# A change to a kernel

A Trainium2 kernel in Tile for eight cores. Each change is traced through the code before it is run; then its result is given, and at the end why.

## The inputs

From the reference program:

~~~python
kernel_name = 'mk_adj_ffn_d1_adj_r2_957d17'
_drawn_inputs = setup_float32
def setup_float32(seed: int=0):
    np.random.seed(seed)
    _w = jnp.asarray
    def _rec_inputs():
        import jax
        import jax.numpy as jnp
        _gk = jax.random.key(0)
        x = -0.0002928 + 1 * jax.random.normal(jax.random.fold_in(_gk, 1), (4096, 256), jnp.float32)
        _a = jax.random.bernoulli(jax.random.fold_in(_gk, 2), 0.000488281, (4096, 4096))
        _a = jnp.logical_or(_a, jnp.swapaxes(_a, -1, -2))
        _a = jnp.logical_or(_a, jnp.eye(4096, dtype=bool))
        _af = _a.astype(jnp.float32)
        _af = _af * jax.random.uniform(jax.random.fold_in(_gk, 3), (4096, 4096), jnp.float32, 0.05, 5.41998)
        adj = _af
        return (x, adj)
    x, adj = _rec_inputs()
    def _L0_gnn_setup():
        import jax, jax.numpy as jnp
        import numpy as np
        N = 4096
        D = 256
        EPS = 1e-12
        key = jax.random.key(0)
        k1, k2 = jax.random.split(key)
        cur = jax.random.normal(k1, (N, D), dtype=jnp.float32)
        incidence_m = jax.random.normal(k2, (N, N), dtype=jnp.float32)
        return {'cur': cur, 'incidence_m': incidence_m}
    _L0_gnn_all = _L0_gnn_setup()
    _L0_gnn_in = {k: v for k, v in _L0_gnn_all.items() if k in ()}
    del _L0_gnn_all
    def _L0_ffn_setup():
        import jax, jax.numpy as jnp
        import numpy as np
        D_MODEL = 256
        DFF = 1024
        E = 8
        K = 2
        B, N = (2, 1024)
        key = jax.random.key(0)
        ks = jax.random.split(key, 6)
        x = jax.random.normal(ks[0], (B, N, D_MODEL), dtype=jnp.float32)
        router_w = jax.random.normal(ks[1], (E, D_MODEL), dtype=jnp.float32) * 0.01
        lim1 = float(np.sqrt(6.0 / (D_MODEL + DFF)))
        w1_all = jax.random.uniform(ks[2], (E, DFF, D_MODEL), minval=-lim1, maxval=lim1, dtype=jnp.float32)
        w2_all = jax.random.uniform(ks[3], (E, D_MODEL, DFF), minval=-lim1, maxval=lim1, dtype=jnp.float32)
        b1_all = jax.random.normal(ks[4], (E, DFF), dtype=jnp.float32) * 0.01
        b2_all = jax.random.normal(ks[5], (E, D_MODEL), dtype=jnp.float32) * 0.01
        return {'x': x, 'router_w': router_w, 'w1_all': w1_all, 'b1_all': b1_all, 'w2_all': w2_all, 'b2_all': b2_all}
    _L0_ffn_all = _L0_ffn_setup()
    _L0_ffn_in = {k: v for k, v in _L0_ffn_all.items() if k in ('router_w', 'w1_all', 'b1_all', 'w2_all', 'b2_all')}
    del _L0_ffn_all
    return {'x': x, 'adj': adj, 'L0_ffn_router_w': _L0_ffn_in['router_w'], 'L0_ffn_w1_all': _L0_ffn_in['w1_all'], 'L0_ffn_b1_all': _L0_ffn_in['b1_all'], 'L0_ffn_w2_all': _L0_ffn_in['w2_all'], 'L0_ffn_b2_all': _L0_ffn_in['b2_all']}
def setup_float32(seed=0):
    import zlib
    import numpy as np
    out = dict(_drawn_inputs(seed))
    spreads = {}
    factors = {'L0_ffn_b1_all': 8.0, 'L0_ffn_b2_all': 8.0}
    for name, (base, spread) in spreads.items():
        noise = np.random.default_rng([zlib.crc32(name.encode()), seed]).standard_normal(out[name].shape)
        drawn = base * np.exp(spread * noise) if base else spread * noise
        out[name] = jnp.asarray(drawn.astype(out[name].dtype))
    for name, factor in factors.items():
        out[name] = (out[name] * factor).astype(out[name].dtype)
    return out
def setup_inputs():
    return {k: jnp.asarray(v).astype(jnp.bfloat16) for k, v in setup_float32(0).items()}
~~~

## The kernel

This version passes the check below.

~~~python
from concourse import mybir, bass
from concourse.libnrt import PhysicalAddress, logical_to_physical_core_id
from concourse.replica_groups import get_dma_mask_from_physical
from concourse.mybir import AluOpType as A, ActivationFunctionType as F, EngineType as ET
N_CORES = 8
GROUPS = [list(range(N_CORES))]
BF = mybir.dt.bfloat16
F32 = mybir.dt.float32
F16 = mybir.dt.float16
I32 = mybir.dt.int32
U32 = mybir.dt.uint32
AX = mybir.AxisListType.X
def input_shard_spec():
    c = ("core_a", "core_b", "hbm")
    return {
        "x": (c, None),
        "adj": (c, None),
        "L0_ffn_w1_all": (None, c, None),
        "L0_ffn_w2_all": (None, c, None),
    }
def kernel(tc, ins, outs):
    nc = tc.nc
    V, S, G, T = nc.vector, nc.scalar, nc.gpsimd, nc.tensor
    x, adj, rw = ins["x"], ins["adj"], ins["L0_ffn_router_w"]
    w1, b1, w2, b2 = (ins["L0_ffn_" + n] for n in ("w1_all", "b1_all", "w2_all", "b2_all"))
    out = outs[0]
    with tc.sbuf_pool(name="main", bufs=1) as P, \
            tc.manual_schedule(engines={ET.PE, ET.Activation, ET.DVE, ET.SP}):
        x_sb = P.tile([128, 2, 2, 256], BF, name="x_sb")
        xv = x[:, :].rearrange("(b p q) d -> b p (q d)", b=2, p=128, q=2)
        for b in range(2):
            nc.sync.dma_start(out=x_sb[:, b, :, :].rearrange("p q d -> p (q d)"), in_=xv[b])
        xt = x_sb[:].rearrange("p b q d -> p (b q) d")
        rwn = P.tile([8, 256], BF, name="rwn")
        nc.sync.dma_start(out=rwn[:], in_=rw[:, :])
        pid = nc.sync.partition_id()
        idf = P.tile([128, 128], F32, name="idf")
        idb = P.tile([128, 128], BF, name="idb")
        su = P.tile([128, 128], BF, name="su")
        ones = P.tile([128, 128], BF, name="ones")
        eps = P.tile([128, 1], F32, name="eps")
        V.memset(eps[:], 1e-5)
        dume = P.tile([128, 1], F32, name="dume")
        S.activation(dume[:], eps[:], F.Sqrt)
        V.memset(ones[:], 1.0)
        G.memset(idf[:], 1.0)
        G.affine_select(idf[:], idf[:], pattern=[[-1, 128]], base=0, channel_multiplier=1,
                        compare_op=A.is_equal, fill=0.0)
        iota_i = P.tile([128, 1024], I32, name="iota_i")
        iota_h = P.tile([128, 1024], F16, name="iota_h")
        iota8 = P.tile([128, 8], F32, name="iota8")
        sid_i = P.tile([128, 8], I32, name="sid_i")
        sid = P.tile([128, 8], F32, name="sid")
        W = 274
        cur_m = P.tile([128, 4, W], BF, name="cur_m")
        V.memset(cur_m[:, :, 256:W], 1.0)
        V.tensor_copy(idb[:], idf[:])
        st1 = P.tile([128, 4, 6], F32, name="st1")
        mv1 = P.tile([128, 4, 2], F32, name="mv1")
        r1 = P.tile([128, 4], F32, name="r1")
        sd1 = P.tile([128, 4], F32, name="sd1")
        xr = P.tile([128, 4, 8], F32, name="xr")
        with tc.psum_pool(name="pps", bufs=1) as PP:
            xT = P.tile([128, 4, 2, 128], BF, name="xT")
            for h in range(2):
                xp = PP.tile([128, 2, 2, 128], BF, name="xp", bufs=2)
                for t in range(2):
                    for k in range(2):
                        T.transpose(xp[:, t, k, :], xt[:, 2 * h + t, k * 128:(k + 1) * 128], idb[:])
                S.copy(xT[:, 2 * h:2 * h + 2, :, :], xp[:])
            rwT = P.tile([128, 2, 8], BF, name="rwT")
            rp = PP.tile([128, 2, 8], BF, name="rp")
            for k in range(2):
                T.transpose(rp[:, k, :], rwn[:, k * 128:(k + 1) * 128], idb[0:8, 0:8])
            S.copy(rwT[:], rp[:])
            xq = PP.tile([128, 5, 8], F32, name="xq")
            for k in range(2):
                T.matmul(xq[:, 4, :], lhsT=ones[:], rhs=rwT[:, k, :], start=k == 0, stop=k == 1)
            for t in range(4):
                for k in range(2):
                    T.matmul(xq[:, t, :], lhsT=xT[:, t, k, :], rhs=rwT[:, k, :], start=k == 0, stop=k == 1)
            nmr = P.tile([128, 4], F32, name="nmr")
            ms = P.tile([128, 4, 8], F32, name="ms")
            xrr = P.tile([128, 4, 8], F32, name="xrr")
            xqs = P.tile([128, 5, 8], F32, name="xqs")
            for t in range(4):
                V.bn_stats(st1[:, t, :], xt[:, t, :])
            for t in range(4):
                V.bn_aggr(mv1[:, t, :], st1[:, t, :])
            S.activation(sd1[:], mv1[:, :, 1], F.Sqrt, bias=eps[:])
            S.copy(xqs[:], xq[:])
            V.reciprocal(r1[:], sd1[:])
            V.scalar_tensor_tensor(nmr[:], mv1[:, :, 0], -1.0, r1[:], op0=A.mult, op1=A.mult)
            for t in (0, 1):
                S.activation(cur_m[:, t, 0:256], xt[:, t, :], F.Identity, scale=r1[:, t:t + 1], bias=nmr[:, t:t + 1])
            V.tensor_tensor(ms[:], mv1[:, :, 0:1].to_broadcast([128, 4, 8]),
                            xqs[:, 4, :].unsqueeze(1).to_broadcast([128, 4, 8]), op=A.mult)
            V.tensor_scalar(cur_m[:, 2, 0:256], xt[:, 2, :], mv1[:, 2, 0:1], r1[:, 2:3], op0=A.subtract, op1=A.mult)
            V.tensor_tensor(xr[:], xqs[:, 0:4, :], ms[:], op=A.subtract)
            V.tensor_scalar(cur_m[:, 3, 0:256], xt[:, 3, :], mv1[:, 3, 0:1], r1[:, 3:4], op0=A.subtract, op1=A.mult)
            V.tensor_tensor(xrr[:], xr[:], r1[:].unsqueeze(2).to_broadcast([128, 4, 8]), op=A.mult)
            V.tensor_copy(cur_m[:, :, 257:265], xrr[:])
            V.tensor_tensor(cur_m[:, :, 265:273], xrr[:], cur_m[:, :, 257:265], op=A.subtract)
        cur = P.tile([128, 8, 4, W], BF, name="cur")
        wmine = P.tile([128, 8, 512], BF, name="wmine")
        wall = [P.tile([128, 8, 512], BF, name="wall%d" % e) for e in range(8)]
        with tc.collective(replica_groups=GROUPS, shared_outs=[cur[:]], sems=1, stream="cur") as cc:
            inc = cc.remote_dma_broadcast_einops(
                cur[:].rearrange("p r t f -> p r (t f)"), cur_m[:].rearrange("p t f -> p (t f)"),
                remote_sem=cc.sems[0], repeat="R p f -> S p R f")
            cc.wait_inc(cc.sems[0], inc, acquire=[cur[:]])
        G.affine_select(su[:], ones[:], pattern=[[1, 128]], base=0, channel_multiplier=-1,
                        compare_op=A.is_gt, fill=0.0)
        G.iota(iota_i[:], pattern=[[1, 1024]], base=0, channel_multiplier=0)
        G.tensor_copy(iota_h[:], iota_i[:])
        G.tensor_copy(iota8[:], iota_i[:, 0:8])
        G.iota(sid_i[:], pattern=[[128, 8]], base=0, channel_multiplier=1)
        G.tensor_copy(sid[:], sid_i[:])
        xc = P.tile([128, 2, 1536], BF, name="xc")
        ytmp = [P.tile([128, 2, 512], BF, name="ytmp%d" % i) for i in range(2)]
        G.memset(xc[:, :, 1024:1536], 0.0)
        for i in range(2):
            G.memset(ytmp[i][:], 0.0)
        bT = P.tile([128, 80], F32, name="bT")
        x2 = P.tile([128, 4, 256], F32, name="x2")
        xln = P.tile([128, 4, 256], BF, name="xln")
        m12 = P.tile([128, 2, 4, 8], F32, name="m12")
        mr = P.tile([128, 2, 4, 8], BF, name="mr")
        tv = P.tile([128, 4, 8], F32, name="tv")
        ti = P.tile([128, 4, 8], U32, name="ti")
        tf = P.tile([128, 4, 2], F32, name="tf")
        rs2 = P.tile([128, 4], F32, name="rs2")
        gts = P.tile([128, 4, 8], BF, name="gts")
        s01 = P.tile([128, 2, 4], F32, name="s01")
        cch = P.tile([128, 3, 4], F32, name="cch")
        offs = P.tile([128, 8], F32, name="offs")
        offi = P.tile([1, 16], I32, name="offi")
        with tc.sbuf_pool(name="gnn", bufs=1) as Q, tc.psum_pool(name="gps", bufs=1) as PG:
            adj_sb = [None] * 4
            adj_v = adj[:, :].rearrange("(b p q) j -> b q p j", b=2, p=128, q=2)
            def load_adj(t, cs=(0, 1)):
                if adj_sb[t] is None:
                    adj_sb[t] = Q.tile([128, 4096], BF, name="adj", bufs=3)
                return [nc.sync.dma_start(out=adj_sb[t][:, c * 2048:(c + 1) * 2048],
                                          in_=adj_v[t // 2, t % 2, :, c * 2048:(c + 1) * 2048]) for c in cs]
            w1n = Q.tile([128, 8, 256], BF, name="w1n")
            w2n = Q.tile([128, 2, 1024], BF, name="w2n")
            bn = Q.tile([80, 128], BF, name="bn")
            mk = [Q.tile([128, 4096], BF, name="mk", bufs=2) for t in range(4)]
            inc = [Q.tile([128, 4096], BF, name="inc", bufs=2) for t in range(4)]
            cn = [Q.tile([128, 2], F32, name="cn%d" % t) for t in range(4)]
            sc = [Q.tile([128, 1], F32, name="sc%d" % t) for t in range(4)]
            incT = [None] * 4
            ag = [None] * 4
            x2T = [None] * 4
            CW = 1024
            def cnt(t, c):
                sl = slice(c * 2048, (c + 1) * 2048)
                r = V.tensor_scalar(mk[t][:, sl], adj_sb[t][:, sl], 0.0, 1e-24 if c == 0 else cn[t][:, 0:1],
                                    op0=A.is_gt, op1=A.add, accum_out=cn[t][:, c:c + 1])
                if c == 1:
                    S.activation(sc[t][:], cn[t][:, 1:2], F.Sqrt)
                return r
            def scale(t, c):
                sl = slice(c * CW, (c + 1) * CW)
                if c % 2 == 0:
                    V.tensor_scalar(inc[t][:, sl], adj_sb[t][:, sl], sc[t][:], None, op0=A.mult)
                else:
                    S.activation(inc[t][:, sl], adj_sb[t][:, sl], F.Copy, scale=sc[t][:])
            def add(t, c):
                sl = slice(c * CW, (c + 1) * CW)
                V.tensor_tensor(inc[t][:, sl], inc[t][:, sl], mk[t][:, sl], op=A.add)
            def tr(t, c):
                if c == 0:
                    incT[t] = Q.tile([128, 16, 128, 2], BF, name="incT", bufs=2)
                sl = slice(c * CW, (c + 1) * CW)
                pt = PG.tile([128, 512], F32, name="pt", bufs=3)
                incf = inc[t][:, sl].bitcast(F32)
                for k in range(4):
                    T.transpose(pt[:, k * 128:(k + 1) * 128], incf[:, k * 128:(k + 1) * 128], idf[:])
                return pt
            def ev(t, c, pt):
                S.copy(incT[t][:, c * 4:(c + 1) * 4, :, :].rearrange("p k i q -> p (k i q)").bitcast(F32), pt[:])
            def mm(t, c):
                if c == 0:
                    ag[t] = PG.tile([128, 512], F32, name="ag", bufs=2)
                for n in range(8 * c, 8 * c + 8):
                    k, q = n // 2, n % 2
                    T.matmul(ag[t][:, 0:273], lhsT=incT[t][:, k, :, q],
                             rhs=cur[:, k // 2, (k % 2) * 2 + q, 0:273], start=n == 0, stop=n == 31)
            lgs = [None] * 4
            st2 = [None] * 4
            def ra(t):
                rd = Q.tile([128, 1], F32, name="rd", bufs=2)
                lg = Q.tile([128, 8], F32, name="lg", bufs=2)
                V.reciprocal(rd[:], ag[t][:, 256:257])
                V.scalar_tensor_tensor(lg[:], ag[t][:, 257:265], rd[:], xr[:, t, :], op0=A.mult, op1=A.add)
                V.scalar_tensor_tensor(x2[:, t, :], ag[t][:, 0:256], rd[:], xt[:, t, :], op0=A.mult, op1=A.add)
                V.scalar_tensor_tensor(lg[:], ag[t][:, 265:273], rd[:], lg[:], op0=A.mult, op1=A.add)
                lgs[t] = lg
            def rb(t):
                st = Q.tile([128, 6], F32, name="st2", bufs=2)
                mv = Q.tile([128, 2], F32, name="mv2", bufs=2)
                sd = Q.tile([128, 1], F32, name="sd2", bufs=2)
                V.bn_stats(st[:], x2[:, t, :])
                V.max(tv[:, t, :], lgs[t][:])
                V.bn_aggr(mv[:], st[:])
                V.max_index(ti[:, t, :], tv[:, t, :], lgs[t][:])
                S.activation(sd[:], mv[:, 1:2], F.Sqrt, bias=eps[:])
                st2[t] = (mv, sd)
            def rc_(t):
                mv, sd = st2[t]
                V.reciprocal(rs2[:, t:t + 1], sd[:])
                V.tensor_scalar(xln[:, t, :], x2[:, t, :], mv[:, 0:1], rs2[:, t:t + 1], op0=A.subtract, op1=A.mult)
            def bias_t():
                bp = PG.tile([128, 80], BF, name="bp", tag="sm", bufs=3)
                T.transpose(bp[:], bn[:], idb[0:80, 0:80])
                S.copy(bT[:], bp[:])
            def wtr(i, eng):
                wp = PG.tile([128, 1024], BF, name="wp", tag="sm", bufs=3)
                if i < 4:
                    for e in range(2):
                        for k in range(2):
                            T.transpose(wp[:, (2 * e + k) * 128:(2 * e + k + 1) * 128],
                                        w1n[:, 2 * i + e, k * 128:(k + 1) * 128], idb[:])
                    eng(wmine[:, 2 * i:2 * i + 2, :].rearrange("p e (f k two) -> p e k two f", k=2, two=2)[:, :, :, 0, :],
                        wp[:, 0:512].rearrange("p (e k f) -> p e k f", e=2, k=2))
                else:
                    g = i - 4
                    for k in range(8):
                        T.transpose(wp[:, k * 128:(k + 1) * 128], w2n[:, g, k * 128:(k + 1) * 128], idb[:])
                    eng(wmine[:, 4 * g:4 * g + 4, :].rearrange("p e (d k two) -> p e k two d", k=8, two=2)[:, :, :, 1, :],
                        wp[:].rearrange("p (k e d) -> p e k d", k=8, e=4))
            load_adj(0)
            load_adj(1, (0,))
            cl = cnt(0, 0)
            cnt(0, 1)
            late = load_adj(1, (1,))
            load_adj(2)
            nc.sync.dma_start(out=w1n[:], in_=w1[:, :, :].rearrange("e f d -> f e d"))
            nc.sync.dma_start(out=w2n[:], in_=w2[:, :, :].rearrange("(g e) d f -> (e d) g f", g=2))
            load_adj(3)
            nc.sync.dma_start(out=bn[0:64, :], in_=b1[:, :].rearrange("e (r f) -> (e r) f", f=128))
            nc.sync.dma_start(out=bn[64:80, :], in_=b2[:, :].rearrange("e (k f) -> (e k) f", f=128))
            tc.add_manual_dep(late[0].ins, cl.ins.name,
                              mybir.DependencyInfo(mybir.DependencyClass.Sync, mybir.DependencyReason.DATA),
                              reason="let the broadcast of cur go first")
            def front(t, h0=None, h1=None, h2=None, h3=None):
                scale(t, 1)
                scale(t, 3)
                scale(t, 0)
                add(t, 0)
                ev(t, 0, tr(t, 0))
                if h0:
                    h0()
                scale(t, 2)
                if t < 3:
                    cnt(t + 1, 0)
                add(t, 1)
                ev(t, 1, tr(t, 1))
                if h1:
                    h1()
                add(t, 2)
                ev(t, 2, tr(t, 2))
                if h2:
                    h2()
                add(t, 3)
                if t < 3:
                    cnt(t + 1, 1)
                ev(t, 3, tr(t, 3))
                if h3:
                    h3()
            def seq(*fs):
                def f():
                    for g in fs:
                        g()
                return f
            def M(t, c):
                return lambda: mm(t, c)
            def wt():
                with tc.collective(replica_groups=GROUPS, shared_outs=[w[:] for w in wall], sems=8,
                                   stream="w") as cc:
                    for e in range(8):
                        inc_ = cc.remote_dma_broadcast_einops(wall[e][:], wmine[:, e, :], remote_sem=cc.sems[e],
                                                              repeat="R p f -> S p R f")
                    for e in range(8):
                        cc.wait_inc(cc.sems[e], inc_, acquire=[wall[e][:]])
            wu = PG.tile([128, 128], F32, name="wu", tag="ag", bufs=2)
            def warm(n):
                return lambda: [T.matmul(wu[:], lhsT=ones[:], rhs=ones[:], start=True, stop=True) for _ in range(n)]
            def W_(i):
                return lambda: wtr(i, S.copy)
            def R(t):
                return lambda: ra(t)
            def RB(t):
                return lambda: rb(t)
            def RC(t):
                return lambda: rc_(t)
            front(0, warm(6), warm(6), warm(6), warm(6))
            mm(0, 0)
            mm(0, 1)
            mm(0, 2)
            front(1, M(0, 3), M(1, 0), seq(R(0), M(1, 1)), seq(RB(0), M(1, 2)))
            front(2, seq(RC(0), M(1, 3)), M(2, 0), seq(R(1), M(2, 1)), seq(RB(1), M(2, 2)))
            front(3, seq(RC(1), M(2, 3), W_(0)), seq(M(3, 0), W_(1)), seq(R(2), M(3, 1), W_(2)),
                  seq(RB(2), M(3, 2), W_(3)))
            RC(2)()
            mm(3, 3)
            wtr(4, S.copy)
            wtr(5, S.copy)
            wt()
            bias_t()
            wu2 = PG.tile([128, 128], F32, name="wu2", tag="pt", bufs=3)
            def warm2(n):
                for _ in range(n):
                    T.matmul(wu2[:], lhsT=ones[:], rhs=ones[:], start=True, stop=True)
            warm2(20)
            ra(3)
            rb(3)
            dum2 = Q.tile([128, 1], F32, name="dum2")
            S.activation(dum2[:], eps[:], F.Exp)
            i8 = iota8[:].unsqueeze(1).to_broadcast([128, 4, 8])
            V.tensor_copy(tf[:], ti[:, :, 0:2])
            rgt = Q.tile([128, 2, 4, 8], F32, name="rgt")
            for j in range(2):
                V.tensor_tensor(m12[:, j, :, :], i8, tf[:, :, j:j + 1].to_broadcast([128, 4, 8]), op=A.is_equal)
                V.tensor_tensor(rgt[:, j, :, :], i8, tf[:, :, j:j + 1].to_broadcast([128, 4, 8]), op=A.is_gt)
            V.tensor_tensor(mr[:, 0, :, :], m12[:, 0, :, :], m12[:, 1, :, :], op=A.add)
            V.tensor_tensor(mr[:, 1, :, :], rgt[:, 0, :, :], rgt[:, 1, :, :], op=A.add)
            tot = PG.tile([128, 2, 8], F32, name="tot", tag="sm", bufs=3)
            for t in range(4):
                T.matmul(tot[:], lhsT=ones[:], rhs=mr[:, :, t, :], start=t == 0, stop=t == 3)
            so = PG.tile([128, 4, 8], F32, name="so", tag="sm", bufs=3)
            T.matmul(so[:], lhsT=su[:], rhs=mr[:, 0, :, :], start=True, stop=False)
            for t in range(3):
                T.matmul(so[:, t + 1:4, :], lhsT=ones[:],
                         rhs=mr[:, 0, t, :].unsqueeze(1).to_broadcast([128, 3 - t, 8]), start=False, stop=False)
            for t in range(4):
                T.matmul(so[:], lhsT=ones[:], rhs=mr[:, 1, t, :].unsqueeze(1).to_broadcast([128, 4, 8]),
                         start=False, stop=t == 3)
            warm2(26)
            V.tensor_scalar(offi[0:1, 0:8], tot[0:1, 0, :], 1.0, None, op0=A.max)
            V.tensor_copy(offi[0:1, 8:16], tot[0:1, 1, :])
            jk = Q.tile([128, 2, 4, 8], F32, name="jk")
            V.tensor_tensor(jk[:], m12[:], so[:].unsqueeze(1).to_broadcast([128, 2, 4, 8]), op=A.mult)
            V.reduce_sum(s01[:], jk[:], axis=AX)
            V.tensor_tensor(cch[:, 2, :], s01[:, 0, :], s01[:, 1, :], op=A.add)
            V.tensor_tensor(cch[:, 1, :], s01[:, 0, :], s01[:, 1, :], op=A.subtract)
            S.activation(cch[:, 0, :], cch[:, 2, :], F.Copy, scale=-0.5)
            S.activation(cch[:, 1, :], cch[:, 1, :], F.Abs, scale=0.5)
            rc_(3)
            V.tensor_copy(offs[:], tot[:, 1, :])
        with tc.sbuf_pool(name="ffn", bufs=1) as Q:
            yT = Q.tile([128, 2, 1536], BF, name="yT")
            Pc = [Q.tile([128, 1024], BF, name="Pc%d" % t) for t in range(4)]
            PT = [Q.tile([128, 512], BF, name="PT%d" % s) for s in range(8)]
            gsl = Q.tile([128, 8], F32, name="gsl")
            o = [Q.tile([128, 256], BF, name="o%d" % b) for b in range(4)]
            oall = [Q.tile([128, 7, 256], BF, name="oall%d" % b) for b in range(4)]
            with tc.psum_pool(name="fps", bufs=1) as PF:
                gx = {}
                for h in range(2):
                    hs = slice(h * 512, (h + 1) * 512)
                    for t in (1, 2, 3):
                        ab = Q.tile([128, 512], F16, name="ab", bufs=6)
                        S.activation(ab[:], iota_h[:, hs], F.Abs, bias=cch[:, 0, t:t + 1])
                        gx[h, t] = ab
                    pb = Q.tile([128, 512], BF, name="pb", bufs=2)
                    V.tensor_scalar(Pc[0][:, hs], iota_h[:, hs], s01[:, 0, 0:1], None, op0=A.is_equal)
                    V.tensor_scalar(pb[:], iota_h[:, hs], s01[:, 1, 0:1], None, op0=A.is_equal)
                    V.tensor_tensor(Pc[0][:, hs], Pc[0][:, hs], pb[:], op=A.add)
                    for t in (1, 2, 3):
                        V.tensor_scalar(Pc[t][:, hs], gx[h, t][:], cch[:, 1, t:t + 1], None, op0=A.is_equal)
                    g2 = [PF.tile([128, 512], F32, name="gx", tag="ph", bufs=4) for k in range(2)]
                    for t in range(4):
                        for k in range(2):
                            T.matmul(g2[k][:], lhsT=xln[:, t, k * 128:(k + 1) * 128], rhs=Pc[t][:, hs],
                                     start=t == 0, stop=t == 3)
                    gx[h] = g2
                for h in range(2):
                    hs = slice(h * 512, (h + 1) * 512)
                    S.copy(xc[:, 0, hs], gx[h][0][:])
                    V.tensor_copy(xc[:, 1, hs], gx[h][1][:])
                _, cnt_r = nc.values_load_multi_w_load_instructions(
                    offi[0:1, 0:8], engines=[ET.PE, ET.Activation, ET.DVE], min_val=0, max_val=512,
                    skip_runtime_bounds_check_because="counts are clamped to 1..512")
                _, off_r = nc.values_load_multi_w_load_instructions(
                    offi[0:1, 8:16], engines=[ET.DVE], min_val=0, max_val=1024,
                    skip_runtime_bounds_check_because="offsets are at most 1024")
                reg = {}
                for nm, eng in (("T", T), ("S", S), ("V", V)):
                    for e in range(8):
                        r = eng.shape_register(e)
                        eng.move_shape([r], [[(1, cnt_r[e])]])
                        reg[nm, e] = r
                def dyn(ap, nm, e):
                    return ap.shape_from_register(reg[nm, e])
                xes = {0: xc}
                def xcopy(e):
                    xe = Q.tile([128, 2, 512], BF, name="xe", bufs=3)
                    V.tensor_copy(xe[:], xc[:, :, bass.ds(off_r[e], 512)])
                    xes[e] = xe
                def expert_a(e):
                    hT = Q.tile([128, 8, 512], BF, name="hT", bufs=2)
                    xe = xes[e]
                    for r in range(8):
                        ph = PF.tile([128, 512], F32, name="ph", bufs=4)
                        for k in range(2):
                            T.matmul(dyn(ph[:], "T", e), lhsT=wall[e][:, r, :].rearrange("p (f k two) -> p k two f", k=2, two=2)[:, k, 0, :],
                                     rhs=dyn(xe[:, k, 0:512], "T", e), start=k == 0, stop=k == 1)
                        bias = bT[:, e * 8 + r:e * 8 + r + 1]
                        if r % 2 == 0 or r == 5:
                            S.activation(dyn(hT[:, r, :], "S", e), dyn(ph[:], "S", e), F.Relu, bias=bias)
                        else:
                            V.tensor_scalar(dyn(hT[:, r, :], "V", e), dyn(ph[:], "V", e), bias, 0.0,
                                            op0=A.add, op1=A.max)
                    return hT
                def expert_b(e, hT):
                    yt = ytmp[e % 2]
                    for k in range(2):
                        py = PF.tile([128, 512], F32, name="py%d" % k, tag="py%d" % k, bufs=1)
                        for r in range(8):
                            T.matmul(dyn(py[:], "T", e),
                                     lhsT=wall[e][:].rearrange("p r (d c two) -> p c two (r d)", c=8, two=2)[
                                         :, r, 1, k * 128:(k + 1) * 128],
                                     rhs=dyn(hT[:, r, :], "T", e), start=r == 0, stop=r == 7)
                        bias = bT[:, 64 + e * 2 + k:64 + e * 2 + k + 1]
                        if k == 0:
                            S.activation(dyn(yt[:, k, :], "S", e), dyn(py[:], "S", e), F.Identity, bias=bias)
                        else:
                            V.tensor_scalar(dyn(yt[:, k, :], "V", e), dyn(py[:], "V", e), bias, None, op0=A.add)
                def ycopy(e):
                    V.tensor_copy(yT[:, :, bass.ds(off_r[e], 512)], ytmp[e % 2][:])
                def gates():
                    d = Q.tile([128, 4, 8], F32, name="d")
                    V.tensor_tensor(d[:], tv[:], tv[:, :, 0:1].to_broadcast([128, 4, 8]), op=A.subtract)
                    V.tensor_tensor(d[:], d[:], rs2[:].unsqueeze(2).to_broadcast([128, 4, 8]), op=A.mult)
                    ex = Q.tile([128, 4, 8], F32, name="ex")
                    S.activation(ex[:], d[:], F.Exp)
                    z = Q.tile([128, 4], F32, name="z")
                    z2 = Q.tile([128, 4], F32, name="z2")
                    g = Q.tile([128, 4, 2], F32, name="g")
                    V.reduce_sum(z[:], ex[:], axis=AX)
                    V.reduce_sum(z2[:], ex[:, :, 0:2], axis=AX)
                    V.scalar_tensor_tensor(z[:], z[:], 1e-9, z2[:], op0=A.mult, op1=A.add)
                    V.reciprocal(z[:], z[:])
                    V.tensor_tensor(g[:], ex[:, :, 0:2], z[:].unsqueeze(2).to_broadcast([128, 4, 2]), op=A.mult)
                    gt = Q.tile([128, 2, 4, 8], F32, name="gt")
                    for j in range(2):
                        V.tensor_tensor(gt[:, j, :, :], m12[:, j, :, :], g[:, :, j:j + 1].to_broadcast([128, 4, 8]),
                                        op=A.mult)
                    V.tensor_tensor(gts[:], gt[:, 0, :, :], gt[:, 1, :, :], op=A.add)
                ge = Q.tile([128, 8, 8], F32, name="ge")
                em = Q.tile([128, 8, 8], F32, name="em")
                V.tensor_tensor(ge[:], sid[:].unsqueeze(2).to_broadcast([128, 8, 8]),
                                offs[:].unsqueeze(1).to_broadcast([128, 8, 8]), op=A.is_ge)
                G.tensor_copy(em[:], ge[:])
                G.tensor_tensor(em[:, :, 0:7], ge[:, :, 0:7], ge[:, :, 1:8], op=A.subtract)
                gs = PF.tile([128, 8, 8], F32, name="gs")
                def pts(s):
                    pp = PF.tile([128, 512], BF, name="ptp", bufs=1)
                    for t in range(4):
                        T.transpose(pp[:, t * 128:(t + 1) * 128], Pc[t][:, s * 128:(s + 1) * 128], idb[:])
                    S.copy(PT[s][:], pp[:])
                def gsm(s):
                    for t in range(4):
                        T.matmul(gs[:, s, :], lhsT=Pc[t][:, s * 128:(s + 1) * 128], rhs=gts[:, t, :],
                                 start=t == 0, stop=t == 3)
                hs_ = {0: expert_a(0)}
                xcopy(1)
                xcopy(2)
                pts(0)
                for e in range(1, 8):
                    hs_[e] = expert_a(e)
                    if e >= 2:
                        ycopy(e - 2)
                    if e + 2 < 8:
                        xcopy(e + 2)
                    pts(e)
                    if e == 2:
                        gates()
                    if e in (5, 6):
                        for q in range(4):
                            gsm(4 * (e - 5) + q)
                    expert_b(e - 1, hs_[e - 1])
                    if e == 7:
                        V.tensor_tensor(em[:], em[:], gs[:], op=A.mult)
                        V.reduce_sum(gsl[:], em[:], axis=AX)
                ycopy(6)
                expert_b(7, hs_[7])
                ycopy(7)
            with tc.psum_pool(name="cps", bufs=1) as PC:
                ysb = [Q.tile([128, 256], BF, name="ysb%d" % s) for s in range(8)]
                po = [PC.tile([128, 256], F32, name="po%d" % t) for t in range(4)]
                def ytr(s):
                    yp = PC.tile([128, 256], BF, name="yp", bufs=4)
                    for k in range(2):
                        T.transpose(yp[:, k * 128:(k + 1) * 128], yT[:, k, s * 128:(s + 1) * 128], idb[:])
                    if s % 2 == 0:
                        S.activation(ysb[s][:], yp[:], F.Copy, scale=gsl[:, s:s + 1])
                    else:
                        V.tensor_scalar(ysb[s][:], yp[:], gsl[:, s:s + 1], None, op0=A.mult)
                def sca(t, s):
                    T.matmul(po[t][:], lhsT=PT[s][:, t * 128:(t + 1) * 128], rhs=ysb[s][:], start=s == 0, stop=s == 7)
                for s in range(8):
                    ytr(s)
                    if s >= 2:
                        sca(0, s - 2)
                for s in (6, 7):
                    sca(0, s)
                for t in range(4):
                    if t >= 1:
                        for s in range(8):
                            sca(t, s)
                    V.tensor_tensor(o[t][:], po[t][:], x2[:, t, :], op=A.add)
                ov = out[:, :].rearrange("(r b p q) d -> b q p r d", r=8, b=2, p=128, q=2)
                with tc.collective(replica_groups=GROUPS, shared_outs=[q[:] for q in oall], sems=4,
                                   stream="o") as cc:
                    for b in range(4):
                        for arm in tc.SwitchCoreId([ET.Pool], n=256):
                            rank = arm.logical % N_CORES
                            dst = logical_to_physical_core_id(arm.logical - rank, arm.node_id_4, trn_type="TRN2")
                            total = 0
                            for r in range(1, N_CORES):
                                src = logical_to_physical_core_id(arm.logical - rank + r, arm.node_id_4,
                                                                  trn_type="TRN2")
                                mask = get_dma_mask_from_physical(src, dst)
                                total += bin(mask).count("1")
                                if r == rank:
                                    pa = PhysicalAddress.from_phys(dst, node_id=arm.node_id_4)
                                    cc.remote_dma(oall[b][:, r - 1, :], o[b][:], remote_sem=cc.sems[b],
                                                  pid=pa.pnc, routing_id=pa.rid, dma_engine_mask=mask)
                            if rank == 0:
                                if b == 0:
                                    cc.wait_entry_barrier(synchronizes=[q[:] for q in oall])
                                cc.wait_inc(cc.sems[b], total, acquire=[oall[b][:]])
                with tc.If(pid == 0):
                    for b in range(4):
                        nc.sync.dma_start(out=ov[b // 2, b % 2, :, 0, :], in_=o[b][:])
                        for lo, hi in ((1, 8),):
                            nc.sync.dma_start(out=ov[b // 2, b % 2, :, lo:hi, :], in_=oall[b][:, lo - 1:hi - 1, :])
~~~

## The check

Each version is built for the chip and then run in the instruction-level simulator with its race detector on. The run must end, and the outputs must be finite and agree with the reference within bounds. A version can fail by a data race, a semaphore race, a deadlock, NaN or inf, wrong values, a read of memory that it has not written, or a refusal by the build. The simulator fills memory that was never written with NaN and refuses most reads of bytes that still belong to an earlier tile. Tile gives a tile its slot at its first write; tiles of one tag take their slots in the order in which the code first writes them, while other ready work may be reordered; a deadlock over slots is found when the kernel is built.

## Change 1, to the kernel above

~~~diff
--- before.py
+++ after.py
@@ -302,12 +302,12 @@
             mm(0, 2)
             front(1, M(0, 3), M(1, 0), seq(R(0), M(1, 1)), seq(RB(0), M(1, 2)))
             front(2, seq(RC(0), M(1, 3)), M(2, 0), seq(R(1), M(2, 1)), seq(RB(1), M(2, 2)))
-            front(3, seq(RC(1), M(2, 3), W_(0)), seq(M(3, 0), W_(1)), seq(R(2), M(3, 1), W_(2)),
-                  seq(RB(2), M(3, 2), W_(3)))
+            front(3, seq(RC(1), M(2, 3), W_(0)), seq(M(3, 0), W_(4)), seq(R(2), M(3, 1), W_(1)),
+                  seq(RB(2), M(3, 2), W_(2)))
             RC(2)()
             mm(3, 3)
-            wtr(4, S.copy)
             wtr(5, S.copy)
+            wtr(3, S.copy)
             wt()
             bias_t()
             wu2 = PG.tile([128, 128], F32, name="wu2", tag="pt", bufs=3)
@@ -315,22 +315,27 @@
                 for _ in range(n):
                     T.matmul(wu2[:], lhsT=ones[:], rhs=ones[:], start=True, stop=True)
             warm2(20)
-            ra(3)
-            rb(3)
-            dum2 = Q.tile([128, 1], F32, name="dum2")
-            S.activation(dum2[:], eps[:], F.Exp)
+            rd3 = Q.tile([128, 1], F32, name="rd", bufs=2)
+            lg3 = Q.tile([128, 8], F32, name="lg", bufs=2)
+            st3 = Q.tile([128, 6], F32, name="st2", bufs=2)
+            mv3 = P.tile([128, 2], F32, name="mv3")
+            sd3 = P.tile([128, 1], F32, name="sd3")
+            V.reciprocal(rd3[:], ag[3][:, 256:257])
+            V.scalar_tensor_tensor(lg3[:], ag[3][:, 257:265], rd3[:], xr[:, 3, :], op0=A.mult, op1=A.add)
+            V.scalar_tensor_tensor(lg3[:], ag[3][:, 265:273], rd3[:], lg3[:], op0=A.mult, op1=A.add)
+            V.max(tv[:, 3, :], lg3[:])
+            V.max_index(ti[:, 3, :], tv[:, 3, :], lg3[:])
+            V.tensor_copy(tf[:], ti[:, :, 0:2])
             i8 = iota8[:].unsqueeze(1).to_broadcast([128, 4, 8])
-            V.tensor_copy(tf[:], ti[:, :, 0:2])
             rgt = Q.tile([128, 2, 4, 8], F32, name="rgt")
             for j in range(2):
                 V.tensor_tensor(m12[:, j, :, :], i8, tf[:, :, j:j + 1].to_broadcast([128, 4, 8]), op=A.is_equal)
+            for j in range(2):
                 V.tensor_tensor(rgt[:, j, :, :], i8, tf[:, :, j:j + 1].to_broadcast([128, 4, 8]), op=A.is_gt)
             V.tensor_tensor(mr[:, 0, :, :], m12[:, 0, :, :], m12[:, 1, :, :], op=A.add)
             V.tensor_tensor(mr[:, 1, :, :], rgt[:, 0, :, :], rgt[:, 1, :, :], op=A.add)
-            tot = PG.tile([128, 2, 8], F32, name="tot", tag="sm", bufs=3)
-            for t in range(4):
-                T.matmul(tot[:], lhsT=ones[:], rhs=mr[:, :, t, :], start=t == 0, stop=t == 3)
-            so = PG.tile([128, 4, 8], F32, name="so", tag="sm", bufs=3)
+            V.scalar_tensor_tensor(x2[:, 3, :], ag[3][:, 0:256], rd3[:], xt[:, 3, :], op0=A.mult, op1=A.add)
+            so = PG.tile([128, 4, 8], F32, name="so", tag="ag", bufs=2)
             T.matmul(so[:], lhsT=su[:], rhs=mr[:, 0, :, :], start=True, stop=False)
             for t in range(3):
                 T.matmul(so[:, t + 1:4, :], lhsT=ones[:],
@@ -338,17 +343,20 @@
             for t in range(4):
                 T.matmul(so[:], lhsT=ones[:], rhs=mr[:, 1, t, :].unsqueeze(1).to_broadcast([128, 4, 8]),
                          start=False, stop=t == 3)
+            tot = PG.tile([128, 2, 8], F32, name="tot", tag="pt", bufs=3)
+            for t in range(4):
+                T.matmul(tot[:], lhsT=ones[:], rhs=mr[:, :, t, :], start=t == 0, stop=t == 3)
             warm2(26)
-            V.tensor_scalar(offi[0:1, 0:8], tot[0:1, 0, :], 1.0, None, op0=A.max)
-            V.tensor_copy(offi[0:1, 8:16], tot[0:1, 1, :])
             jk = Q.tile([128, 2, 4, 8], F32, name="jk")
             V.tensor_tensor(jk[:], m12[:], so[:].unsqueeze(1).to_broadcast([128, 2, 4, 8]), op=A.mult)
             V.reduce_sum(s01[:], jk[:], axis=AX)
-            V.tensor_tensor(cch[:, 2, :], s01[:, 0, :], s01[:, 1, :], op=A.add)
-            V.tensor_tensor(cch[:, 1, :], s01[:, 0, :], s01[:, 1, :], op=A.subtract)
-            S.activation(cch[:, 0, :], cch[:, 2, :], F.Copy, scale=-0.5)
-            S.activation(cch[:, 1, :], cch[:, 1, :], F.Abs, scale=0.5)
-            rc_(3)
+            V.bn_stats(st3[:], x2[:, 3, :])
+            V.scalar_tensor_tensor(cch[:, 0, :], s01[:, 0, :], -1.0, s01[:, 1, :], op0=A.mult, op1=A.subtract)
+            V.tensor_tensor(cch[:, 2, :], s01[:, 0, :], s01[:, 1, :], op=A.subtract)
+            V.bn_aggr(mv3[:], st3[:])
+            S.activation(cch[:, 1, :], cch[:, 2, :], F.Abs)
+            V.tensor_scalar(offi[0:1, 0:8], tot[0:1, 0, :], 1.0, None, op0=A.max)
+            V.tensor_copy(offi[0:1, 8:16], tot[0:1, 1, :])
             V.tensor_copy(offs[:], tot[:, 1, :])
         with tc.sbuf_pool(name="ffn", bufs=1) as Q:
             yT = Q.tile([128, 2, 1536], BF, name="yT")
@@ -363,24 +371,26 @@
                     hs = slice(h * 512, (h + 1) * 512)
                     for t in (1, 2, 3):
                         ab = Q.tile([128, 512], F16, name="ab", bufs=6)
-                        S.activation(ab[:], iota_h[:, hs], F.Abs, bias=cch[:, 0, t:t + 1])
+                        S.activation(ab[:], iota_h[:, hs], F.Abs, bias=cch[:, 0, t:t + 1], scale=2.0)
                         gx[h, t] = ab
+                    if h == 0:
+                        S.activation(sd3[:], mv3[:, 1:2], F.Sqrt, bias=eps[:])
                     pb = Q.tile([128, 512], BF, name="pb", bufs=2)
                     V.tensor_scalar(Pc[0][:, hs], iota_h[:, hs], s01[:, 0, 0:1], None, op0=A.is_equal)
                     V.tensor_scalar(pb[:], iota_h[:, hs], s01[:, 1, 0:1], None, op0=A.is_equal)
                     V.tensor_tensor(Pc[0][:, hs], Pc[0][:, hs], pb[:], op=A.add)
                     for t in (1, 2, 3):
                         V.tensor_scalar(Pc[t][:, hs], gx[h, t][:], cch[:, 1, t:t + 1], None, op0=A.is_equal)
+                        if t == 2 and h == 0:
+                            V.reciprocal(rs2[:, 3:4], sd3[:])
+                            V.tensor_scalar(xln[:, 3, :], x2[:, 3, :], mv3[:, 0:1], rs2[:, 3:4],
+                                            op0=A.subtract, op1=A.mult)
                     g2 = [PF.tile([128, 512], F32, name="gx", tag="ph", bufs=4) for k in range(2)]
                     for t in range(4):
                         for k in range(2):
                             T.matmul(g2[k][:], lhsT=xln[:, t, k * 128:(k + 1) * 128], rhs=Pc[t][:, hs],
                                      start=t == 0, stop=t == 3)
                     gx[h] = g2
-                for h in range(2):
-                    hs = slice(h * 512, (h + 1) * 512)
-                    S.copy(xc[:, 0, hs], gx[h][0][:])
-                    V.tensor_copy(xc[:, 1, hs], gx[h][1][:])
                 _, cnt_r = nc.values_load_multi_w_load_instructions(
                     offi[0:1, 0:8], engines=[ET.PE, ET.Activation, ET.DVE], min_val=0, max_val=512,
                     skip_runtime_bounds_check_because="counts are clamped to 1..512")
@@ -393,6 +403,10 @@
                         r = eng.shape_register(e)
                         eng.move_shape([r], [[(1, cnt_r[e])]])
                         reg[nm, e] = r
+                for h in range(2):
+                    hs = slice(h * 512, (h + 1) * 512)
+                    S.copy(xc[:, 0, hs], gx[h][0][:])
+                    V.tensor_copy(xc[:, 1, hs], gx[h][1][:])
                 def dyn(ap, nm, e):
                     return ap.shape_from_register(reg[nm, e])
                 xes = {0: xc}
@@ -400,30 +414,41 @@
                     xe = Q.tile([128, 2, 512], BF, name="xe", bufs=3)
                     V.tensor_copy(xe[:], xc[:, :, bass.ds(off_r[e], 512)])
                     xes[e] = xe
-                def expert_a(e):
-                    hT = Q.tile([128, 8, 512], BF, name="hT", bufs=2)
-                    xe = xes[e]
+                hts = {}
+                def step(e, hook=None):
+                    if e < 8:
+                        hts[e] = Q.tile([128, 8, 512], BF, name="hT", bufs=2)
                     for r in range(8):
-                        ph = PF.tile([128, 512], F32, name="ph", bufs=4)
-                        for k in range(2):
-                            T.matmul(dyn(ph[:], "T", e), lhsT=wall[e][:, r, :].rearrange("p (f k two) -> p k two f", k=2, two=2)[:, k, 0, :],
-                                     rhs=dyn(xe[:, k, 0:512], "T", e), start=k == 0, stop=k == 1)
-                        bias = bT[:, e * 8 + r:e * 8 + r + 1]
-                        if r % 2 == 0 or r == 5:
-                            S.activation(dyn(hT[:, r, :], "S", e), dyn(ph[:], "S", e), F.Relu, bias=bias)
-                        else:
-                            V.tensor_scalar(dyn(hT[:, r, :], "V", e), dyn(ph[:], "V", e), bias, 0.0,
-                                            op0=A.add, op1=A.max)
-                    return hT
-                def expert_b(e, hT):
-                    yt = ytmp[e % 2]
-                    for k in range(2):
-                        py = PF.tile([128, 512], F32, name="py%d" % k, tag="py%d" % k, bufs=1)
-                        for r in range(8):
-                            T.matmul(dyn(py[:], "T", e),
-                                     lhsT=wall[e][:].rearrange("p r (d c two) -> p c two (r d)", c=8, two=2)[
-                                         :, r, 1, k * 128:(k + 1) * 128],
-                                     rhs=dyn(hT[:, r, :], "T", e), start=r == 0, stop=r == 7)
+                        if e < 8:
+                            ph = PF.tile([128, 512], F32, name="ph", bufs=4)
+                            for k in range(2):
+                                T.matmul(dyn(ph[:], "T", e),
+                                         lhsT=wall[e][:, r, :].rearrange("p (f k two) -> p k two f", k=2, two=2)[
+                                             :, k, 0, :],
+                                         rhs=dyn(xes[e][:, k, 0:512], "T", e), start=k == 0, stop=k == 1)
+                            bias = bT[:, e * 8 + r:e * 8 + r + 1]
+                            if r % 2 == 0:
+                                S.activation(dyn(hts[e][:, r, :], "S", e), dyn(ph[:], "S", e), F.Relu, bias=bias)
+                            else:
+                                V.tensor_scalar(dyn(hts[e][:, r, :], "V", e), dyn(ph[:], "V", e), bias, 0.0,
+                                                op0=A.add, op1=A.max)
+                        if e > 0:
+                            mm2(e - 1, r)
+                        if hook:
+                            hook(r)
+                pys = {}
+                def mm2(e, i):
+                    k = i // 4
+                    if i % 4 == 0:
+                        pys[k] = PF.tile([128, 512], F32, name="py%d" % k, tag="py%d" % k, bufs=1)
+                    py = pys[k]
+                    for r in (2 * (i % 4), 2 * (i % 4) + 1):
+                        T.matmul(dyn(py[:], "T", e),
+                                 lhsT=wall[e][:].rearrange("p r (d c two) -> p c two (r d)", c=8, two=2)[
+                                     :, r, 1, k * 128:(k + 1) * 128],
+                                 rhs=dyn(hts[e][:, r, :], "T", e), start=r == 0, stop=r == 7)
+                    if i % 4 == 3:
+                        yt = ytmp[e % 2]
                         bias = bT[:, 64 + e * 2 + k:64 + e * 2 + k + 1]
                         if k == 0:
                             S.activation(dyn(yt[:, k, :], "S", e), dyn(py[:], "S", e), F.Identity, bias=bias)
@@ -466,34 +491,30 @@
                     for t in range(4):
                         T.matmul(gs[:, s, :], lhsT=Pc[t][:, s * 128:(s + 1) * 128], rhs=gts[:, t, :],
                                  start=t == 0, stop=t == 3)
-                hs_ = {0: expert_a(0)}
+                def hook(e):
+                    def f(r):
+                        if r == 1 and e >= 2:
+                            ycopy(e - 2)
+                        if r == 3 and e + 1 < 8 and e > 0:
+                            xcopy(e + 1)
+                        if r == 5:
+                            pts(e)
+                            if e in (5, 6):
+                                for q in range(4):
+                                    gsm(4 * (e - 5) + q)
+                        if e == 3 and r == 6:
+                            gates()
+                    return f
                 xcopy(1)
-                xcopy(2)
-                pts(0)
-                for e in range(1, 8):
-                    hs_[e] = expert_a(e)
-                    if e >= 2:
-                        ycopy(e - 2)
-                    if e + 2 < 8:
-                        xcopy(e + 2)
-                    pts(e)
-                    if e == 2:
-                        gates()
-                    if e in (5, 6):
-                        for q in range(4):
-                            gsm(4 * (e - 5) + q)
-                    expert_b(e - 1, hs_[e - 1])
-                    if e == 7:
-                        V.tensor_tensor(em[:], em[:], gs[:], op=A.mult)
-                        V.reduce_sum(gsl[:], em[:], axis=AX)
+                for e in range(8):
+                    step(e, hook(e))
+                V.tensor_tensor(em[:], em[:], gs[:], op=A.mult)
+                V.reduce_sum(gsl[:], em[:], axis=AX)
                 ycopy(6)
-                expert_b(7, hs_[7])
-                ycopy(7)
-            with tc.psum_pool(name="cps", bufs=1) as PC:
                 ysb = [Q.tile([128, 256], BF, name="ysb%d" % s) for s in range(8)]
-                po = [PC.tile([128, 256], F32, name="po%d" % t) for t in range(4)]
-                def ytr(s):
-                    yp = PC.tile([128, 256], BF, name="yp", bufs=4)
+                po = [PF.tile([128, 256], F32, name="po%d" % t, tag="ph", bufs=4) for t in range(4)]
+                def ytr(s, tag):
+                    yp = PF.tile([128, 256], BF, name="yp", tag=tag, bufs=1)
                     for k in range(2):
                         T.transpose(yp[:, k * 128:(k + 1) * 128], yT[:, k, s * 128:(s + 1) * 128], idb[:])
                     if s % 2 == 0:
@@ -502,16 +523,20 @@
                         V.tensor_scalar(ysb[s][:], yp[:], gsl[:, s:s + 1], None, op0=A.mult)
                 def sca(t, s):
                     T.matmul(po[t][:], lhsT=PT[s][:, t * 128:(t + 1) * 128], rhs=ysb[s][:], start=s == 0, stop=s == 7)
-                for s in range(8):
-                    ytr(s)
-                    if s >= 2:
-                        sca(0, s - 2)
-                for s in (6, 7):
-                    sca(0, s)
+                step(8)
+                for s in range(4):
+                    ytr(s, ("ptp", "gs")[s % 2])
+                ycopy(7)
+                for s in range(3):
+                    for t in range(4):
+                        sca(t, s)
+                for s in range(4, 8):
+                    ytr(s, ("ptp", "gs", "py0", "py1")[s - 4])
                 for t in range(4):
-                    if t >= 1:
-                        for s in range(8):
-                            sca(t, s)
+                    sca(t, 3)
+                for t in range(4):
+                    for s in range(4, 8):
+                        sca(t, s)
                     V.tensor_tensor(o[t][:], po[t][:], x2[:, t, :], op=A.add)
                 ov = out[:, :].rearrange("(r b p q) d -> b q p r d", r=8, b=2, p=128, q=2)
                 with tc.collective(replica_groups=GROUPS, shared_outs=[q[:] for q in oall], sems=4,
~~~

### Trace

1. The hunks, in order.
- Weight transposes: the order becomes 0, 4, 1, 2, 5, 3. Tag "sm", `wmine`, `w1n`, `w2n`.
- `ra(3)`/`rb(3)` are written out inline; the tiles share names "rd", "lg", "st2"; new `mv3`, `sd3` in `P`; `dum2` goes; `x2[:, 3, :]` is computed later.
- `so` moves to tag "ag", `tot` to tag "pt"; `so` precedes `tot`.
- `cch` is doubled, `ab` gets `scale=2.0`; the normalisation of block 3 moves into the ffn pool.
- The `xc` copies move behind the register loads.
- `expert_a`/`expert_b` become `step`/`mm2`, interleaved per r; the calls `ycopy`, `xcopy`, `pts`, `gates`, `gsm` move into `hook`.
- Pool "cps" goes; `po` takes tag "ph", `yp` takes "ptp", "gs", "py0", "py1"; `ytr(0..3)` comes before `ycopy(7)`.

2. Weight order. `wtr(4)` reads `w2n` with g=0, loaded before `load_adj(3)`, and writes the `two` = 1 elements of `wmine` experts 0 to 3. `wtr(0..3)` write the `two` = 0 elements of expert pairs. All six indices 0, 4, 1, 2, 5, 3 occur once before `wt()`. Each `wp` is evacuated by `S.copy` in the same call, so three "sm" slots suffice. Closed.

3. Gnn PSUM slots: pt 3, ag 2, sm 3, eight banks as before. Tag "ag" is first written in the order wu, ag0, ag1, ag2, ag3, so. Could `so` wait on something later than itself? It needs a slot from ag2 or ag3. ag2 is last read by `ra(2)` in `front(3)`; ag3 by `V.scalar_tensor_tensor(x2[:, 3, :], ag[3][:, 0:256], ...)`, which stands above `so`. Closed. Tag "pt": all `pt` tiles are drained by `ev`; `wu2` keeps one slot through `warm2(26)`, and `tot` takes another, so `start=True` of `wu2` clears bits in a different bank. The same holds for `so`. Its own group starts with one full-width `start=True` and then only adds. Closed.

4. Block 3 router. `rd3` and `lg3` reuse slots from t=1, whose last readers are `ra(1)` and `rb(1)`. `st3` is first written by `V.bn_stats(st3[:], x2[:, 3, :])`, after `x2[:, 3, :]`, and read by `bn_aggr` inside the gnn pool. `tv[:, 3, :]` and `ti[:, 3, :]` are written before `V.tensor_copy(tf[:], ti[:, :, 0:2])`. `lg3` adds both logit halves and `xr` before `V.max`, as `ra` did. Every VectorE instruction here has at most one PSUM tensor: the pairs are `ag` with `xr`, `lg3` or `xt`, which are in SBUF. Closed.

5. `mv3` and `sd3`: used after the gnn pool ends, so the question is whether their bytes survive. They are `P` tiles, and `P` is open to the end of the kernel. They add 12 bytes per partition before padding, while `dum2` goes; no space sum is needed. `P.tile` is called while `gnn` is open, but the slot is given at the first write, so nothing printed forbids it.

6. `cch` arithmetic. New `cch[:, 0] = (s0 * -1) - s1 = -(s0+s1)`, `cch[:, 2] = s0 - s1`, `cch[:, 1] = |s0 - s1|`. Then `ab = |2*iota - (s0+s1)|`, equal to |s0-s1| exactly when iota is s0 or s1. Is F16 exact? The largest value is below 2*1023 = 2046, and integers up to 2048 are exact in F16. An example: s0=100, s1=901: iota 100 gives |200-1001| = 801, and iota 901 gives 801; iota 101 gives 799. ScalarE computes in FP32 internally by the Trainium skill's ScalarE page, so the sum is exact before the write. Closed.

7. Late normalisation. In h=0, ScalarE runs three Abs and then `sd3`; VectorE writes Pc[1], Pc[2], then `rs2[:, 3:4]` and `xln[:, 3, :]`, then Pc[3]. The matmuls that read `xln[:, 3]` come below the loop. `rs2` as a whole is next read in `gates()` at step 3. No reader precedes the write, and no wait points forward. Closed.

8. `xc` copies after the register loads. `offi` is written in gnn; the four `gx` tiles fill the four "ph" slots until the copies. The first `ph` of `step(0)` stands below the copies, so its slot wait is met. `xcopy(1)` also stands below. Closed.

9. `step` by hand.
- e=0: eight `ph`, no `mm2`; hook r=5 does `pts(0)`.
- e=1: `mm2(0, r)` after each `ph`; i=0..3 accumulate py0 over r pairs (0,1), (2,3), (4,5), (6,7), i=4..7 the same into py1. `start` is at r=0, `stop` at r=7. py0, py1 and `ph` are separate banks, so the open groups do not clear each other's bits. `xcopy(2)` at r=3 precedes `step(2)`.
- e=4: `hts[4]` takes the slot of `hts[2]`, last read by `mm2(2, 7)` in step 3. `ycopy(2)` at r=1 reads `ytmp[0]`, while `mm2(3, ...)` writes `ytmp[1]`.
- e=7: `ycopy(5)` at r=1; `mm2(6, 7)` completes `ytmp[0]`; no `xcopy(8)`.
`xcopy(e+1)` with three slots frees expert e-2's tile, or none in the first trips. Closed.
`step(8)` skips the `e < 8` body and runs `mm2(7, 0..7)` into `ytmp[1]`, already read by `ycopy(5)`. `ycopy` runs 0 to 7 ascending on VectorE, which the overwriting of tails needs.

10. Gates. `gates()` at e=3 writes `gts`; `gsm` runs at e=5 (s 0..3) and e=6 (s 4..7); `em` times `gs` follows step 7, and `gsl` precedes the first `ytr`. Each `gs[:, s, :]` group finishes before the next begins, so a cleared bit leaves finished data in place. Closed.

11. `ytr(0..3)` before `ycopy(7)`. Columns 0..511 of `yT` are read before expert 7 is copied. Could expert 7 own columns below 512? The core has 512 tokens with two distinct experts each: 1024 slots, and expert 7 is chosen at most once per token. So off_7 = 1024 - cnt_7 >= 512. Columns 0..511 are therefore final after `ycopy(6)`, and `ycopy(0)` wrote all of 0..511 at least once. `ycopy(7)` reads 512 columns from off_7, ending at most at 1536, the width of `yT`. `ytr(4..7)` come after it. Values closed for any routing.

12. Final banks. fps has ph 4, py0, py1, gs, ptp: eight. `po` tiles are first written in order po0..po3 by `sca(0..3, 0)`, after the last `ph` was drained in step 7. `yp` on "gs" (s=1, 3, 5) waits for the `em` product above it; on "ptp" (0, 2, 4) for `pts(7)`; on "py0" and "py1" for the readers in `mm2(7, 3)` and `mm2(7, 7)`. All stand earlier in the code. Each `po[t]` has its own bank; s runs 0, 1, 2 then 3 then 4..7, with start at 0 and stop at 7. `PT[s]` is written by `pts(s)`, s = 0..7. Closed.

13. Output part: `o[t]` is written after s=7 and the collective code is unchanged, now under `fps`. Its barrier and waits remain.

14. Weighing: no step leaves a fault. The riskiest new access is the read of `yT` columns 0..511 before `ycopy(7)`; it closes because two distinct experts per token force off_7 >= 512, and `ycopy(6)` precedes it. What remains is the builder's treatment of `P.tile` inside the open gnn pool, which nothing printed speaks against. The forecast is a pass.

Verdict before the run: it passes the check (chance of passing: 87 in 100).

### Result

The version passed the check.

## Why change 1 passed

A near version deadlocked:

~~~text
concourse.bass_interp.DeadlockException: Deadlock detected!
Core 0, ins I-777, BassTilePoolBoundary (release boundary of pool gnn) from kernel.py::138 deadlocked waiting for instruction I-812, InstActivation from kernel.py::377 to complete in instruction I-777
Core 0, ins I-777, BassTilePoolBoundary (release boundary of pool gnn) from kernel.py::138 deadlocked waiting for instruction I-819, InstReciprocal from kernel.py::385 to complete in instruction I-777
Core 0, ins I-777, BassTilePoolBoundary (release boundary of pool gnn) from kernel.py::138 deadlocked waiting for instruction I-820, InstTensorScalarPtr from kernel.py::386 to complete in instruction I-777
[cut]
~~~

From that version to this one:

~~~diff
--- before.py
+++ after.py
@@ -319,6 +319,6 @@
             lg3 = Q.tile([128, 8], F32, name="lg", bufs=2)
             st3 = Q.tile([128, 6], F32, name="st2", bufs=2)
-            mv3 = Q.tile([128, 2], F32, name="mv2", bufs=2)
-            sd3 = Q.tile([128, 1], F32, name="sd2", bufs=2)
+            mv3 = P.tile([128, 2], F32, name="mv3")
+            sd3 = P.tile([128, 1], F32, name="sd3")
             V.reciprocal(rd3[:], ag[3][:, 256:257])
             V.scalar_tensor_tensor(lg3[:], ag[3][:, 257:265], rd3[:], xr[:, 3, :], op0=A.mult, op1=A.add)
~~~

The easiest place to break was the late normalisation of block 3. `S.activation(sd3[:], mv3[:, 1:2], F.Sqrt, bias=eps[:])`, `V.reciprocal(rs2[:, 3:4], sd3[:])` and the `xln[:, 3, :]` write now stand inside the ffn pool, after pool gnn has closed. The lines that keep this right are `mv3 = P.tile([128, 2], F32, name="mv3")` and `sd3 = P.tile([128, 1], F32, name="sd3")`: pool `main` stays open to the end.

In the near version both tiles came from `Q`, which there is pool gnn. The message shows the release boundary of gnn waiting for an InstActivation, an InstReciprocal and an InstTensorScalarPtr. Counted from the hunk headers, its lines 377, 385 and 386 are the Sqrt, the reciprocal and the `xln` line; the message names no tiles. Under `manual_schedule` they are ordered behind writes of ffn tiles on their engines, and those writes wait for the release of gnn, so the boundary waits for its own successors. The deciding rule, a pool's release waits for every access to its tiles, comes from the message and fits the release step of the Tile description.

In the kernel before the change `rc_(3)` ran inside gnn, so tiles from `Q` were safe there.

The `yT` read ahead of `ycopy(7)` holds too: two distinct experts per token put expert 7 at offset 512 or more.

On a chip. No chip run of this version is shown, and a pass in the simulator leaves that open.

The trace in hindsight. The forecast was right. Step 5 decided it: it asked whether the bytes of `mv3` and `sd3` survive gnn and closed on `P` being open to the end. It framed the risk as lost bytes; the near run shows a deadlock at the pool boundary instead, but the same lines close both. The recounted numbers hold: 2046 in step 6, 1024 - cnt_7 >= 512 in step 11, eight banks in steps 3 and 12. One statement is false: step 11 says that `ycopy(7)` reads 512 columns from off_7, but it writes them, since `yT` is the destination and `ytmp[1]` the source; the end at 1536 holds all the same. The doubt in steps 5 and 14 about `P.tile` inside the open gnn pool rested on unseen builder behaviour; the pass settles it for the build. Step 14 ranked the `yT` read as riskiest.

To carry over. When instructions move from one pool's block to a later one, check that every tile they touch comes from a pool still open there; a tile of the closed pool makes its release wait for instructions behind it.
